# A change to a kernel

A Trainium2 kernel in raw Bass. Each change is traced through the code before it is run; then its result is given, and at the end why.

## The inputs

From the reference program:

~~~python
kernel_name = 'mk_decoder_preln_d2_seqx_r8_ee9d0e'
~~~

The reference program's inputs, by name, type and shape:

~~~text
x: float32 [2, 512, 128]
ctx_1024: float32 [2, 154, 128]
mask_BxSxS2_bk1: bool [2, 512, 154]
L0_attn_w_qkv: float32 [384, 128]
L0_attn_w_proj: float32 [128, 128]
L0_attn_q_norm_w: float32 [8]
L0_attn_k_norm_w: float32 [8]
L0_xattn_Wq: float32 [128, 1024]
L0_xattn_Wk: float32 [128, 1024]
L0_xattn_Wv: float32 [128, 1024]
L0_xattn_Wo: float32 [1024, 128]
L0_xattn_bo: float32 [128]
L0_ffn_ln1_w: float32 [128]
L0_ffn_c_attn_w: float32 [128, 384]
L0_ffn_c_proj_w: float32 [128, 128]
L0_ffn_ln2_w: float32 [128]
L0_ffn_router_w: float32 [128, 8]
L0_ffn_w1: float32 [128, 2048]
L0_ffn_w2: float32 [2048, 128]
L1_xattn_Wq: float32 [128, 128]
L1_xattn_bq: float32 [128]
L1_xattn_Wk: float32 [128, 128]
L1_xattn_bk: float32 [128]
L1_xattn_Wv: float32 [128, 128]
L1_xattn_bv: float32 [128]
L1_ffn_rw1: float32 [128, 128]
L1_ffn_rb1: float32 [128]
L1_ffn_rw2: float32 [128, 8]
L1_ffn_rb2: float32 [8]
L1_ffn_we1: float32 [8, 128, 512]
L1_ffn_be1: float32 [8, 512]
L1_ffn_we2: float32 [8, 512, 128]
L1_ffn_be2: float32 [8, 128]
~~~

## The kernel

This version passes the check below. Parts that the changes do not touch are left out, as marked.

~~~python
from contextlib import ExitStack
import concourse.bass as bass
from concourse import mybir
P = 128
NB = 2
NT = 4
TOK = NT * P
CTX = 154
REM = CTX - P
RP = 32
HC = CTX // 2
H = 16
HD = 8
# ... lines 14 to 17 left out
SLOT = 64
E = 8
# ... lines 20 to 26 left out
L1X_SCALE = P ** -0.5
ALU = mybir.AluOpType
ACT = mybir.ActivationFunctionType
FP = mybir.dt.float32
BF = mybir.dt.bfloat16
U8 = mybir.dt.uint8
AX = mybir.AxisListType.X
CHUNKS = [[(0, 0)], [(1, 0), (3, 384)], [(2, 0)]]
PT_AT = [0, TOK, 2 * TOK, TOK + 384]
C_ID, C_CAUSAL, C_CAUSALT, C_COS, C_SIN, C_TRI, C_END = 0, 128, 640, 768, 800, 832, 896
def decoder(nc, a, out):
    with ExitStack() as ctx:
        def sb(name, shape, dt=FP):
            return ctx.enter_context(nc.sbuf_tensor(name, shape, dt))
# ... lines 41 to 45 left out
        bank = [ctx.enter_context(nc.psum_tensor(f"bank{i}", [P, 512], FP)) for i in range(8)]
        con = sb("con", [P, C_END])
        ident = con[:, C_ID:C_ID + P]
# ... lines 49 to 60 left out
        ctxT = sb("ctxT", [P, NB * CTX])
        mask8 = sb("mask8", [P, NB * NT, CTX], U8)
        mask = sb("mask", [P, NB * NT, CTX])
        rows = sb("rows", [P, 4, P])
        bo, ln1_w, ln2_w, bv_row = (rows[:, i, :] for i in range(4))
        rb2 = sb("rb2", [P, E])
        cols = sb("cols", [P, 3 + E * F1])
        bq, bk, rb1, be1 = cols[:, 0:1], cols[:, 1:2], cols[:, 2:3], cols[:, 3:3 + E * F1]
        wq_l1 = sb("wq_l1", [P, 3, P])
# ... lines 70 to 82 left out
        zT = sb("zT", [P, NB, TOK])
# ... lines 84 to 99 left out
        slots = sb("slots", [P, 2, NT * H * SLOT], BF)
        qs, ks = (slots[:, i, :].rearrange("p (n c) -> p n c", c=SLOT) for i in range(2))
        v9 = sb("v9", [P, NT, H, 32])
        o_quad = sb("o_quad", [P, TOK])
        qkT = sb("qkT", [P, 3, 3 * TOK], BF)
        qmT = sb("qmT", [P, 2, TOK], BF)
        s_scr = sb("s_scr", [P, 2, TOK], BF)
        top = sb("top", [P, 2, NT, 2])
        pT = sb("pT", [P, 2, 2, 5 * TOK // 2])
        rsum = sb("rsum", [P, NT, 4])
        o_tok = sb("o_tok", [P, NT, P])
        oT = sb("oT", [P, TOK])
        kTx = sb("kTx", [P, NB, XC, CTX])
        wide = sb("wide", [P, 8, TOK])
        qTx = oxT = hT = wide
# ... lines 115 to 117 left out
        flat = pT[:].rearrange("p a h n -> p (a h n)")
        xpT = flat[:, 0:4 * TOK].rearrange("p (a h q) -> p a h q", a=2, h=2)
        xrT = flat[0:2 * RP, 4 * TOK:6 * TOK].rearrange("p (a q) -> p a q", a=2)
        xp = flat[:, 6 * TOK:6 * TOK + 8 * CTX].rearrange("p (a h k) -> p a h k", a=4, h=2)
        xq = o_quad[:, 0:8 * RP].rearrange("p (a h k) -> p a h k", a=4, h=2)
        xs = flat[:, 6 * TOK + 8 * CTX:6 * TOK + 12 * CTX].rearrange("p (a h k) -> p a h k", a=2, h=2)
        rT = sb("rT", [P, TOK])
        logit = sb("logit", [P, NT, E])
        g_max = sb("g_max", [P, NT])
        g_e = sb("g_e", [P, NT, E])
        g_cmp = sb("g_cmp", [P, NT * E, E])
        g_eq = sb("g_eq", [P, NT * E, E])
        g_rank = sb("g_rank", [P, NT * E])
# ... lines 131 to 155 stand in the diff
            ("x", x[:], a["x"].rearrange("b (t p) c -> p (b t) c", p=P)),
            ("con", con[:], a["con"]),
            ("att0", w_qkv[0][:], a["w_qkvT"]),
            ("qk_w", qk_w[:, 0, :], a["qn"].to_broadcast([P, HD])),
            ("qk_w", qk_w[:, 1, :], a["kn"].to_broadcast([P, HD])),
            ("ctx", ctxT[:], a["ctxT"]),
            ("wk_x", wk_x, a["xWk"]),
            ("wv_x", wv_x, a["xWv"]),
            ("l1kv", wq_l1[:], a["l1_wqkv"].rearrange("j p c -> p j c")),
            ("cols", cols[:], a["cols"]),
            ("rows", rows[:, 0, :], a["bo"].to_broadcast([P, P])),
            ("rows", rows[:, 1, :], a["ln1"].to_broadcast([P, P])),
            ("rows", rows[:, 2, :], a["ln2"].to_broadcast([P, P])),
            ("rows", rows[:, 3, :], a["bv"].to_broadcast([P, P])),
# ... lines 170 to 188 left out
        def loaded(eng, group):
            eng.wait_ge(sem(f"load_{group}"), group_size[group])
        x_stored = sem("x_stored")
        z_ready = sem("z_ready")
        x_added = sem("x_added")
# ... lines 194 to 200 left out
        def _(sp):
            for group, dst, src in loads:
                if group == "moe1":
                    sp.wait_ge(x_added, 4)
                sp.dma_start(dst, src).then_inc(sem(f"load_{group}"), 16)
            out_v = out.rearrange("b (t p) c -> p (b t) c", p=P)
            for b in range(NB):
                sp.wait_ge(x_added, 12 + b + 1)
                sp.dma_start(out_v[:, tiles(b), :], x[:, tiles(b), :]).then_inc(x_stored, 16)
            sp.wait_ge(x_stored, 16 * NB)
        @block.tensor
        def _(pe):
            mm, tr = nc.tensor.matmul, nc.tensor.transpose
            def context():
# ... lines 215 to 219 left out
                loaded(pe, "ctx")
                loaded(pe, "wk_x")
                for b in range(NB):
                    for c in range(XC):
                        o = start()
                        mm(o[:, 0:CTX], wk_x[:, c * P:c * P + P], ctxT[:, b * CTX:b * CTX + CTX],
# ... lines 226 to 254 left out
            def turn_z(s, b):
                pe.wait_ge(z_ready, 2 * s + b + 1)
# ... lines 257 to 259 left out
            def transpose_z(s, b):
                turn_z(s, b)
                pe.wait_ge(zT_ready, zt_index(s, b) + 1)
            def causal_attention(s, b):
# ... lines 264 to 267 left out
                if s == 2 or b == 1:
                    pe.wait_ge(x_added, 2 * s + b)
# ... lines 270 to 288 left out
                def turn_qm(u):
                    g = NP * b + u
                    pe.wait_ge(S("max_ready"), g + 1)
# ... lines 292 to 309 left out
                def scores(u, c):
                    g = NP * b + u
                    m = 6 * g + c
                    if m >= 3:
                        pe.wait_ge(S("pT_ready"), m - 2)
# ... lines 315 to 321 left out
                def values(u, j):
                    g = NP * b + u
                    if j == 0:
                        if u % 2 == 0 and g:
                            pe.wait_ge(S("o_done"), g // 2)
                        pe.wait_ge(S("pT_ready"), 6 * (g + 1))
# ... lines 328 to 332 left out
                    if j == NT - 1:
                        last.then_inc(S("o_full"), 1)
# ... lines 335 to 380 left out
            def cross_attention(b):
# ... lines 382 to 384 left out
                pe.wait_ge(x_added, 2 + b)
                for c in range(XC):
                    n = XC * b + c
                    if c >= 2:
                        pe.wait_ge(S("q_ready"), n - 1)
                    mm(bank[c % 2][:], wq_x[:, c * P:c * P + P], zT[:, b, :], start=True, stop=True)\
                        .then_inc(S("q_full"), 1)
                pe.wait_ge(S("q_ready"), XC * (b + 1))
                def scores(i):
# ... lines 394 to 401 left out
                    last.then_inc(S("s_full"), 1)
                def transposes(i):
# ... lines 404 to 406 left out
                    if g % 2 == 0 and g >= 4:
                        pe.wait_ge(S("pT_ready"), g // 2 - 1)
# ... lines 409 to 414 left out
                    if g % 2:
                        last.then_inc(S("pT_full"), 1)
                    last = tr(bank[6][0:2 * RP, t * P:t * P + P], xq[:, g % 4].rearrange("p h k -> p (h k)"), ident)
                    last.then_inc(S("rT_full"), 1)
                def values(c, part):
                    g = XC * b + c
                    if part == 0:
                        pe.wait_ge(S("pT_ready"), 2 * g + 2)
# ... lines 423 to 427 left out
                    else:
                        pe.wait_ge(S("rT_ready"), g + 1)
                        mm(bank[7][:], vr[:, b, c, :], xrT[:, g % 2, :], start=False, stop=True,
                           skip_group_check=True).then_inc(S("o_full"), 1)
# ... lines 432 to 448 left out
            def experts(s):
                n, fc = (0, F0) if s == 3 else (1, F1)
                S = lambda name: sem(f"m{s}_{name}")
                def router_input(b):
                    if s == 3:
                        return
                    mm(bank[0][:], rw1[:], zT[:, b, :], start=True, stop=True).then_inc(S("r_full"), 1)
                def logits(b):
# ... lines 457 to 460 left out
                    src, w = (zT[:, b, :], router) if s == 3 else (rT, rw2)
                    for t in range(NT):
                        last = mm(bank[1][:, t * E:t * E + E], src[:, t * P:t * P + P], w[:],
                                  start=True, stop=True)
                    last.then_inc(S("logit_full"), 1)
                def hidden(g):
                    b, e = divmod(g, E)
                    for c in range(fc):
# ... lines 469 to 472 left out
                        mm(bank[2 + m % 4][:], w1[n][:, f * P:f * P + P], zT[:, b, :],
                           start=True, stop=True).then_inc(S("h_full"), 1)
                def down(g):
# ... lines 476 to 479 left out
                    for t in range(NT):
                        for c in range(fc):
                            last = mm(bank[6 + g % 2][:, t * P:t * P + P],
# ... lines 483 to 485 left out
                def turn_gates(b):
                    pe.wait_ge(S("gate_ready"), b + 1)
                    for t in range(NT):
                        last = tr(bank[0][0:E, t * P:t * P + P], gate[:, b, t, :], ident)
                    last.then_inc(S("gT_full"), 1)
                def second_bias(b):
# ... lines 492 to 494 left out
                    else:
                        pe.wait_ge(x_added, 2 * s + b)
                    for t in range(NT):
                        last = mm(bank[1][:, t * P:t * P + P], gateT[:, t * P:t * P + P], be2[:],
                                  start=True, stop=True)
                    last.then_inc(S("be2_full"), 1)
                pe.wait_ge(x_added, 2 * s)
                transpose_z(s, 0)
                loaded(pe, "router" if s == 3 else "l1r")
                router_input(0)
                logits(0)
                loaded(pe, "moe0" if s == 3 else "moe1")
                for g in range(NB * E + 1):
# ... lines 508 to 510 left out
                        pe.wait_ge(zT_ready, zt_index(s, 1) + 1)
                        router_input(1)
                    if g:
                        down(g - 1)
                    if g == 0:
                        turn_z(s, 1)
                    if g == 1:
                        logits(1)
                    if s == 6 and g % E == BIAS_STEP and g < NB * E:
# ... lines 520 to 579 stand in the diff
            context()
            for b in range(NB):
                if b == 0:
                    pe.wait_ge(pre_done, PRE)
                causal_attention(0, b)
            for b in range(NB):
                cross_attention(b)
# ... lines 587 to 596 stand in the diff
            af = nc.scalar.activation
            own = sem("act_own")
            own_n = [0]
            def link(ins):
                own_n[0] += 1
                ins.then_inc(own, 1)
                act.wait_ge(own, own_n[0])
            norms = [0]
            def use_log_exp():
                nc.scalar.preload_act_table_set("natural_log_exp_and_others")
            def layer_norm():
                norms[0] += 1
                act.wait_ge(log_in, norms[0])
                link(af(ln_log[:], ln_var[:], ACT.Ln))
                af(ln_r0[:], ln_log[:], ACT.Exp, scale=-0.5).then_inc(log_out, 1)
            def copy_zT(s, b):
                act.wait_ge(zT_full, zt_index(s, b) + 1)
                nc.scalar.copy(zT[:, b, :], bank[0][:]).then_inc(zT_ready, 1)
            def context():
                i = 0
                for b in range(NB):
                    for c in range(XC):
                        i += 1
                        act.wait_ge(pre_full, i)
                        nc.scalar.copy(kTx[:, b, c, :], bank[(i - 1) % 4][:, 0:CTX]).then_inc(pre_done, 1)
                act.wait_ge(setup, 1)
                for b in range(NB):
                    for w in range(2):
                        i += 1
                        act.wait_ge(pre_full, i)
                        nc.scalar.copy(vx[:, b, 8 * w:8 * w + 8, :],
# ... lines 628 to 631 left out
                    for h in range(2):
                        r = slice(RP * h, RP * h + REM)
                        last = nc.scalar.copy(vr[r, b, :, XD * h:XD * h + XD],
                                              bank[(i - 1) % 4][r, :].rearrange("p (c d) -> p c d", d=XD))
                    last.then_inc(pre_done, 1)
                loaded(act, "cols")
                for b in range(NB):
                    i += 1
                    act.wait_ge(pre_full, i)
                    af(k1T[:, b, :], bank[(i - 1) % 4][:, 0:CTX], ACT.Identity, bias=bk).then_inc(pre_done, 1)
                    for h in range(2):
                        i += 1
                        act.wait_ge(pre_full, i)
                        nc.scalar.copy(v1[:, b, h, :], bank[(i - 1) % 4][0:HC, 0:P]).then_inc(pre_done, 1)
            def causal_attention(s, b):
                S = lambda name: sem(f"a{s}_{name}")
                copy_zT(s, b)
                for t in range(2):
# ... lines 650 to 652 left out
                    af(qk[:, 0, rows_t, :], src[:, 0], ACT.Copy, scale=1.0 if s == 0 else SELF_SCALE)
                    nc.scalar.copy(qk[:, 1, rows_t, :], src[:, 1])
                    nc.scalar.copy(v9[:, t, :, 0:HD], src[:, 2]).then_inc(S("qk_copied"), 1)
                if s == 0:
                    act.wait_ge(S("rms_in"), b + 1)
                    link(af(rms_l[:], rms_v[:], ACT.Ln))
                    af(rms_0[:], rms_l[:], ACT.Exp, scale=-0.5).then_inc(S("rms_out"), 1)
                act.wait_ge(S("qk_ready"), b + 1)
                n = NT * H
                def parts(i, dst, at, times):
                    src = (qk[:, i] if at == 0 else rest[:, i]).unsqueeze(2).to_broadcast([P, n, times, HD])
                    return nc.scalar.copy(dst[:, :, at:at + times * HD].rearrange("p n (r d) -> p n r d", r=times), src)
# ... lines 665 to 680 left out
                def copy_qmT(u):
                    g = NP * b + u
                    act.wait_ge(S("qm_full"), g + 1)
                    nc.scalar.copy(qmT[:, g % 2, :], bank[0][:].bitcast(BF)[:, 0:TOK]).then_inc(S("qm_turned"), 1)
# ... lines 685 to 688 left out
                for u in range(NP):
                    g = NP * b + u
                    if g >= 2:
                        act.wait_ge(S("o_full"), g - 1)
                    for c in range(6):
# ... lines 694 to 696 left out
                        af(pT[:, g % 2, c // 3, at:at + w], bank[4 + m % 3][:, 0:w], ACT.Exp)\
                            .then_inc(S("pT_ready"), 1)
# ... lines 699 to 703 left out
                nc.scalar.copy(oT[:, :], bank[0][:]).then_inc(S("oT_ready"), 1)
            def cross_attention(b):
                S = lambda name: sem(f"x_{name}")
                copy_zT(1, b)
                for c in range(XC):
                    act.wait_ge(S("q_full"), XC * b + c + 1)
                    nc.scalar.copy(qTx[:, c, :], bank[c % 2][:]).then_inc(S("q_ready"), 1)
                n = XC * NT
                def exps(i):
# ... lines 713 to 716 left out
                    for hh in range(2):
                        last = af(xp[:, g % 4, hh, 0:CTX], xs[:, g % 2, hh, :], ACT.Exp,
                                  bias=xneg[:, g % 2, hh:hh + 1], scale=-1.0,
                                  accum_out=xsum[:, g % 4, hh:hh + 1])
                    last.then_inc(S("p_ready"), 1)
                def copy_pT(k):
                    g = n // 2 * b + k
                    act.wait_ge(S("pT_full"), g + 1)
                    if g >= 4:
                        act.wait_ge(S("o_full"), g // 2 - 1)
                    at = g % 2 * 2 * P
                    nc.scalar.copy(xpT[:, g // 2 % 2, :, at:at + 2 * P].rearrange("p h (t q) -> p t h q", t=2),
                                   bank[4 + g % 2][:].rearrange("p (t h q) -> p t h q", t=2, h=2))\
                        .then_inc(S("pT_ready"), 1)
# ... lines 731 to 735 left out
            def experts(s):
                fc = F0 if s == 3 else F1
                S = lambda name: sem(f"m{s}_{name}")
                def router_input(b):
                    if s == 6:
                        act.wait_ge(S("r_full"), b + 1)
                        af(rT[:], bank[0][:], ACT.Silu, bias=rb1).then_inc(S("r_ready"), 1)
                def exp_logits(b):
                    act.wait_ge(S("gate_in"), b + 1)
                    af(g_e[:], logit[:], ACT.Exp).then_inc(S("gate_out"), 1)
                copy_zT(s, 0)
                router_input(0)
                exp_logits(0)
                for g in range(NB * E):
                    for c in range(fc):
# ... lines 751 to 755 left out
                        if s == 3:
                            ins = af(hT[:, m % 8, :], bank[2 + m % 4][:], ACT.Gelu)
                        else:
                            ins = af(hT[:, m % 8, :], bank[2 + m % 4][:], ACT.Silu, bias=be1[:, f:f + 1])
                        ins.then_inc(S("h_ready"), 1)
                    if g == 0:
                        copy_zT(s, 1)
                    if g == 1:
                        router_input(1)
                    if g == 2:
                        exp_logits(1)
                    if s == 6 and g % E == BIAS_STEP:
                        act.wait_ge(S("gT_full"), g // E + 1)
                        nc.scalar.copy(gateT[:], bank[0][0:E, :]).then_inc(S("gT_ready"), 1)
                    if s == 3 and g == E + 1:
                        use_log_exp()
                        layer_norm()
# ... lines 773 to 817 stand in the diff
            context()
            def batches(s, stage):
                for b in range(NB):
                    stage(b)
                    layer_norm()
                    if s == 1:
                        layer_norm()
            batches(0, lambda b: causal_attention(0, b))
# ... lines 826 to 833 stand in the diff
            for hh in range(2):
                other = slice(SLOT * (1 - hh), SLOT * (1 - hh) + SLOT)
                last = nc.gpsimd.memset(qkT[other, :, (1 + hh) * TOK:(2 + hh) * TOK], 0.0)
            last.then_inc(sem("zeroed"), 1)
            for g in range(NB * XC * NT):
                pool.wait_ge(sem("x_rs_ready"), g + 1)
                nc.gpsimd.tensor_tensor(xq[:, g % 4, :, 0:REM], xp[:, g % 4, :, P:CTX],
                                        xrs[:, g % 4, :].unsqueeze(2).to_broadcast([P, 2, REM]), ALU.mult)
                p = xp[:, g % 4, :, 0:P]
                nc.gpsimd.tensor_tensor(p, p, xrs[:, g % 4, :].unsqueeze(2).to_broadcast([P, 2, P]), ALU.mult)\
                    .then_inc(sem("x_p_normed"), 1)
        @block.vector
        def _(dve):
            v = nc.vector
            own = sem("dve_own")
            own_n = [0]
            def link(ins):
                own_n[0] += 1
                ins.then_inc(own, 1)
                dve.wait_ge(own, own_n[0])
            norms = [0]
            def inverse_root(r, r0, var, tmp):
                link(v.tensor_tensor(tmp, r0, r0, ALU.mult))
                link(v.tensor_tensor(tmp, tmp, var, ALU.mult))
                link(v.tensor_scalar(tmp, tmp, -0.5, 1.5, ALU.mult, ALU.add))
                link(v.tensor_tensor(r, r0, tmp, ALU.mult))
            def layer_norm(b, src, dst, weight=None, done=None):
                norms[0] += 1
                for t in range(NT):
                    ins = v.bn_stats(ln_stats[:, t, :], src[:, NT * b + t, :])
                link(ins)
                for t in range(NT):
                    ins = v.bn_aggr(ln_mv[:, t, :], ln_stats[:, t, :])
                link(ins)
                v.tensor_scalar(ln_var[:], ln_mv[:, :, 1], EPS_LN, None, ALU.add).then_inc(log_in, 1)
                dve.wait_ge(log_out, norms[0])
                dve.wait_ge(log_in, norms[0])
                inverse_root(ln_r[:], ln_r0[:], ln_var[:], ln_t[:])
                for t in range(NT):
                    ins = v.tensor_scalar(dst[:, NT * b + t, :], src[:, NT * b + t, :], ln_mv[:, t, 0:1],
                                          ln_r[:, t:t + 1], ALU.subtract, ALU.mult)
                if weight is not None:
                    link(ins)
                    d = dst[:, tiles(b), :]
                    ins = v.tensor_tensor(d, d, weight.unsqueeze(1).to_broadcast([P, NT, P]), ALU.mult)
                if done is None:
                    link(ins)
                else:
                    ins.then_inc(done, 1)
            def next_input(s, b):
                if s == 2:
                    loaded(dve, "rows")
                    layer_norm(b, x, y)
                    layer_norm(b, y, z, ln1_w, done=z_ready)
                elif s == 3:
                    layer_norm(b, y, z, ln2_w, done=z_ready)
                else:
                    layer_norm(b, x, z, done=z_ready)
            def make_constants():
                loaded(dve, "con")
                v.tensor_copy(ident_bf[:], ident)
# ... lines 895 to 901 left out
                loaded(dve, "qk_w")
# ... lines 903 to 912 left out
            def causal_attention(s, b):
                S = lambda name: sem(f"a{s}_{name}")
                for t in range(2, NT):
# ... lines 916 to 921 left out
                    ins = v.tensor_copy(v9[:, t, :, 0:HD], src[:, 2])
                ins.then_inc(S("v_ready"), 1)
# ... lines 924 to 962 left out
                def maximum(n_item):
# ... lines 964 to 978 left out
                    v.scalar_tensor_tensor(q_t[:, :, :, TERM * HD + 1], top[:, g % 2], -1.0,
                                           q_t[:, :, :, TERM * HD], ALU.mult, ALU.subtract)\
                        .then_inc(S("max_ready"), 1)
                def copy_quad(k):
                    dve.wait_ge(S("o_full"), NP * b + 2 * k + 2)
                    v.tensor_copy(o_quad[:], bank[7][:]).then_inc(S("quad_ready"), 1)
                def outputs(k):
# ... lines 986 to 989 left out
                    v.tensor_tensor(dst, o[:, :, :, 0:HD], rsum[:].unsqueeze(3).to_broadcast([P, NT, 4, HD]),
                                    ALU.mult).then_inc(S("o_done"), 1)
# ... lines 992 to 1007 left out
                v.tensor_tensor(dst[:, tiles(b), :], dst[:, tiles(b), :],
                                bank[7][:].rearrange("p (t c) -> p t c", t=NT), ALU.add).then_inc(x_added, 1)
                dve.wait_ge(x_added, 2 * s + b + 1)
            def cross_attention(b):
# ... lines 1012 to 1017 left out
                def maxima(i):
                    g = n * b + i
                    t = i % NT
                    dve.wait_ge(S("s_full"), g + 1)
                    if g >= 2:
                        dve.wait_ge(S("p_ready"), g - 1)
                    for hh in range(2):
                        ins = v.tensor_tensor_reduce(xs[:, g % 2, hh, :], bank[2 * (g % 2) + hh][:, 0:CTX],
                                                     mask[:, NT * b + t, :], -X_SCALE, -LOWEST, ALU.add,
                                                     ALU.min, xneg[:, g % 2, hh:hh + 1])
                    ins.then_inc(S("max_done"), 1)
                def invert(i):
                    g = n * b + i
                    dve.wait_ge(S("p_ready"), g + 1)
                    v.reciprocal(xrs[:, g % 4, :], xsum[:, g % 4, :]).then_inc(S("rs_ready"), 1)
                def copy_rT(c):
                    g = XC * b + c
                    dve.wait_ge(S("rT_full"), NT * (g + 1))
                    if g >= 2:
                        dve.wait_ge(S("o_full"), g - 1)
                    v.tensor_copy(xrT[:, g % 2, :], bank[6][0:2 * RP, :]).then_inc(S("rT_ready"), 1)
                def copy_oT(c):
                    g = XC * b + c
                    dve.wait_ge(S("o_full"), g + 1)
# ... lines 1042 to 1053 left out
                xb = x[:, tiles(b), :]
                loaded(dve, "rows")
                link(v.tensor_tensor(xb, xb, bo.unsqueeze(1).to_broadcast([P, NT, P]), ALU.add))
                dve.wait_ge(S("proj_full"), b + 1)
                v.tensor_tensor(xb, xb, bank[7][:].rearrange("p (t c) -> p t c", t=NT), ALU.add)\
                    .then_inc(x_added, 1)
                dve.wait_ge(x_added, 2 + b + 1)
            def gate_logits(s, b):
# ... lines 1062 to 1066 left out
                else:
                    loaded(dve, "l1r")
                    link(v.tensor_tensor(logit[:], src, rb2[:].unsqueeze(1).to_broadcast([P, NT, E]), ALU.add))
                link(v.tensor_reduce(g_max[:], logit[:], AX, ALU.max))
                v.tensor_tensor(logit[:], logit[:], g_max[:].unsqueeze(2).to_broadcast([P, NT, E]), ALU.subtract)\
                    .then_inc(S("gate_in"), 1)
            def gates(s, b):
# ... lines 1074 to 1076 left out
                if s == 3:
                    link(v.tensor_reduce(g_sum[:], g_e[:], AX, ALU.add))
                    link(v.reciprocal(g_sum[:], g_sum[:]))
                    link(v.tensor_tensor(g_e[:], g_e[:], g_sum[:].unsqueeze(2).to_broadcast([P, NT, E]), ALU.mult))
                by = g_e if s == 3 else logit
                for t in range(NT):
# ... lines 1083 to 1087 left out
                    ins = v.tensor_tensor(ge, ge, tri, ALU.mult)
                link(ins)
                link(v.tensor_tensor(g_cmp[:], g_cmp[:], g_eq[:], ALU.add))
                link(v.tensor_reduce(g_rank[:], g_cmp[:], AX, ALU.add))
                ge = g_e[:].rearrange("p t e -> p (t e)")
                link(v.scalar_tensor_tensor(ge, g_rank[:], 1.5, ge, ALU.is_lt, ALU.mult))
                link(v.tensor_reduce(g_sum[:], g_e[:], AX, ALU.add))
                link(v.reciprocal(g_sum[:], g_sum[:]))
                v.tensor_tensor(gate[:, b], g_e[:], g_sum[:].unsqueeze(2).to_broadcast([P, NT, E]), ALU.mult)\
                    .then_inc(S("gate_ready"), 1)
                dve.wait_ge(S("gate_ready"), b + 1)
            def experts(s):
# ... lines 1100 to 1104 left out
                for g in range(NB * E):
                    b, e = divmod(g, E)
                    dve.wait_ge(S("e_full"), g + 1)
                    for t in range(NT):
                        dst = total[:, NT * b + t, :]
                        ins = v.scalar_tensor_tensor(dst, bank[6 + g % 2][:, t * P:t * P + P], gate[:, b, t, e:e + 1],
                                                     dst, ALU.mult, ALU.add)
                    ins.then_inc(S("e_done"), 1)
                    dve.wait_ge(S("e_done"), g + 1)
                    if g == 1:
                        gates(s, 1)
                    if e < E - 1:
                        continue
                    tb, xb = total[:, tiles(b), :], x[:, tiles(b), :]
                    if s == 6:
                        dve.wait_ge(S("be2_full"), b + 1)
                        link(v.tensor_tensor(tb, tb, bank[1][:].rearrange("p (t c) -> p t c", t=NT), ALU.add))
                    v.tensor_tensor(xb, xb, tb, ALU.add).then_inc(x_added, 1)
# ... lines 1123 to 1183 stand in the diff
                    next_input(s + 1, b)
            batches(0, lambda b: causal_attention(0, b))
# ... lines 1186 to 1193 stand in the diff
VALUES_AFTER_ODD = ((), (), (0,), (1,), (2,), (3,))
BIAS_STEP = 4
def zt_index(s, b):
    return 2 * s + b - (2 if s > 4 else 0)
def kernel(**inputs):
    import numpy as np
    import concourse.bacc as bacc
    from concourse.bass_utils import run_bass_kernel_spmd
    def arr(name):
# ... lines 1203 to 1206 left out
    con[:, C_CAUSAL + TOK - P:C_CAUSAL + TOK] = np.where(r[None, :] <= r[:, None], 0.0, -3.0e38)
    con[:, C_CAUSALT:C_CAUSALT + P] = np.where(r[:, None] <= r[None, :], 0.0, -3.0e38)
    freqs = np.float32(32.0) ** (-np.arange(0, HD, 2, dtype=np.float32) / np.float32(HD))
    ang = np.arange(TOK, dtype=np.float32)[:, None] * freqs[None, :].astype(np.float32)
# ... lines 1211 to 1218 left out
    ins = {
        "x": arr("x"), "con": con, "w_qkvT": arr("L0_attn_w_qkv").T, "w_projT": arr("L0_attn_w_proj").T,
        "qn": arr("L0_attn_q_norm_w").reshape(1, HD), "kn": arr("L0_attn_k_norm_w").reshape(1, HD),
        "ctxT": arr("ctx_1024").reshape(NB * CTX, P).T, "xWq": arr("L0_xattn_Wq"), "xWk": arr("L0_xattn_Wk"),
# ... lines 1223 to 1234 left out
    for name, value in ins.items():
# ... lines 1236 to 1239 left out
    out = nc.dram_tensor("out_x", (NB, TOK, P), FP, kind="ExternalOutput").ap()
# ... lines 1241 to 1243 left out
~~~

## The check

Each version is built for the chip and then run in the instruction-level simulator with its race detector on. The run must end, and the outputs must be finite and agree with the reference within bounds. A version can fail by a data race, a semaphore race, a deadlock, NaN or inf, wrong values, a read of memory that it has not written, or a refusal by the build. The simulator fills memory that was never written with NaN and refuses most reads of bytes that still belong to an earlier tile. The race detector takes semaphore waits and drains, with what follows from them, as order. Queue order serves between TensorE's matmuls and transposes, except in the row-tile case below; on another engine it does not order a compute instruction's write after an earlier compute instruction's read, whatever the distance. It also counts as data races, when nothing orders them, two engines on one PSUM bank and 32-partition quadrant, reads included; two matmuls from different row tiles of one tiling mode into one bank and quadrant; and two Pool instructions in which different Q7 cores both read or both write the same 16 partitions, the cores being counted from each operand's start partition. A wait on an engine's compute instruction covers its earlier compute instructions. Most reads of SBUF or PSUM bytes last written under another tensor's name are refused, padding included.

## Change 1, to the kernel above

~~~diff
--- before.py
+++ after.py
@@ -131,25 +131,17 @@
         g_sum = sb("g_sum", [P, NT])
         gate = sb("gate", [P, NB, NT, E])
         gateT = sb("gateT", [E, TOK])
-        a_max = sb("a_max", [P, NT])
-        a_e = wide[:, 0, :].rearrange("p (t c) -> p t c", t=NT)
-        a_sum = sb("a_sum", [P, NT])
-        a_log = sb("a_log", [P, NT])
-        a_nb = sb("a_nb", [P, NT])
-        a_p = wide[:, 1, :].rearrange("p (t c) -> p t c", t=NT)
-        a_lp = wide[:, 2, :].rearrange("p (t c) -> p t c", t=NT)
-        a_scr = wide[:, 3, :].rearrange("p (t c) -> p t c", t=NT)
-        a_ent = sb("a_ent", [P, NT])
-        a_nent = sb("a_nent", [P, NT])
-        a_pT = wide[:, 4, :]
-        a_lpT = wide[:, 5, :]
-        b_p, b_pT = (slots[:, i, :].bitcast(FP).rearrange("p (t k) -> p t k", t=NT) for i in range(2))
-        b_sum = sb("b_sum", [P, NT])
-        b_rs = sb("b_rs", [P, NT])
+        a_max, a_sum, a_log, a_nb, a_ent, a_nent, b_sum, b_rs, c_max, c_neg = (
+            sb(name, [P, NB, NT]) for name in ("a_max", "a_sum", "a_log", "a_nb", "a_ent", "a_nent",
+                                               "b_sum", "b_rs", "c_max", "c_neg"))
+        a_p, a_lp = ([wide[:, 4 * b + i, :].rearrange("p (t c) -> p t c", t=NT) for b in range(NB)] for i in range(2))
+        a_pT, a_lpT = ([wide[:, 4 * b + i, :] for b in range(NB)] for i in (2, 3))
+        a_scr = [flat[:, (8 + b) * TOK:(9 + b) * TOK].rearrange("p (t c) -> p t c", t=NT) for b in range(NB)]
+        b_p, b_pT = ([slots[:, i, :].bitcast(FP).rearrange("p (t k) -> p t k", t=NT),
+                      flat[:, 4 * i * TOK:4 * (i + 1) * TOK].rearrange("p (t k) -> p t k", t=NT)] for i in range(2))
+        q1T = [oT[:], o_tok[:].rearrange("p t c -> p (t c)")]
         k1T = sb("k1T", [P, NB, CTX])
         v1 = sb("v1", [HC, NB, 2, P])
-        c_max = sb("c_max", [P, NT])
-        c_neg = sb("c_neg", [P, NT])
         def tiles(b):
             return slice(NT * b, NT * b + NT)
         loads = [
@@ -520,60 +512,71 @@
                         turn_gates(g // E)
                     if s == 6 and g % E == BIAS_STEP + 1 and g < NB * E:
                         second_bias(g // E)
-            def divergence_attention(b):
+            def divergence_attention():
                 S = lambda name: sem(f"d_{name}")
-                pe.wait_ge(x_added, 8 + b)
-                pe.wait_ge(S("p_ready"), NT * (b + 1))
-                for t in range(NT):
-                    last = tr(bank[0][:, t * P:t * P + P], a_p[:, t, :], ident)
-                last.then_inc(S("t_full"), 1)
-                pe.wait_ge(S("lp_ready"), NT * (b + 1))
-                for t in range(NT):
-                    last = tr(bank[1][:, t * P:t * P + P], a_lp[:, t, :], ident)
-                last.then_inc(S("t_full"), 1)
-                pe.wait_ge(S("t_ready"), 2 * (b + 1))
-                for t in range(NT):
-                    mm(bank[2 + t][:], a_pT[:, t * P:t * P + P], a_lpT, start=True, stop=True)\
-                        .then_inc(S("s_full"), 1)
-                for t in range(NT):
-                    pe.wait_ge(S("e_ready"), NT * b + t + 1)
-                    g = NT * b + t
-                    if t >= 2:
-                        pe.wait_ge(S("eT_ready"), g - 1)
-                    for j in range(NT):
-                        last = tr(bank[t % 2][:, j * P:j * P + P], b_p[:, t, j * P:j * P + P], ident)
-                    last.then_inc(S("eT_full"), 1)
-                for t in range(NT):
-                    pe.wait_ge(S("eT_ready"), NT * b + t + 1)
-                    for j in range(NT):
-                        last = mm(bank[7][:, t * P:t * P + P], b_pT[:, t, j * P:j * P + P],
-                                  z[:, NT * b + j, :], start=(j == 0), stop=(j == NT - 1))
-                last.then_inc(S("o_full"), 1)
-            def cross_attention_1(b):
+                pe.wait_ge(x_added, 8)
+                own = [(bank[0], bank[1]), (bank[6], bank[7])]
+                for b in range(NB):
+                    pe.wait_ge(S("p_ready"), NT * (b + 1))
+                    for t in range(NT):
+                        last = tr(own[b][0][:, t * P:t * P + P], a_p[b][:, t, :], ident)
+                    last.then_inc(S("t_full"), 1)
+                    pe.wait_ge(S("lp_ready"), NT * (b + 1))
+                    for t in range(NT):
+                        last = tr(own[b][1][:, t * P:t * P + P], a_lp[b][:, t, :], ident)
+                    last.then_inc(S("t_full"), 1)
+                for b in range(NB):
+                    pe.wait_ge(S("t_ready"), 2 * (b + 1))
+                    for t in range(NT):
+                        if b:
+                            pe.wait_ge(S("e_ready"), NT * (b - 1) + t + 1)
+                        mm(bank[2 + t][:], a_pT[b][:, t * P:t * P + P], a_lpT[b], start=True, stop=True)\
+                            .then_inc(S("s_full"), 1)
+                for b in range(NB):
+                    for t in range(NT):
+                        g = NT * b + t
+                        pe.wait_ge(S("e_ready"), g + 1)
+                        if t >= 2:
+                            pe.wait_ge(S("eT_ready"), g - 1)
+                        for j in range(NT):
+                            last = tr(own[b][t % 2][:, j * P:j * P + P], b_p[b][:, t, j * P:j * P + P], ident)
+                        last.then_inc(S("eT_full"), 1)
+                for b in range(NB):
+                    pe.wait_ge(S("eT_ready"), NT * (b + 1))
+                    for t in range(NT):
+                        for j in range(NT):
+                            last = mm(own[b][0][:, t * P:t * P + P], b_pT[b][:, t, j * P:j * P + P],
+                                      z[:, NT * b + j, :], start=(j == 0), stop=(j == NT - 1))
+                    last.then_inc(S("o_full"), 1)
+            def cross_attention_1():
                 S = lambda name: sem(f"c_{name}")
-                transpose_z(5, b)
-                pe.wait_ge(x_added, 10 + b)
-                mm(bank[1][:], wq_l1[:, 0, :], zT[:, b, :], start=True, stop=True).then_inc(S("q_full"), 1)
-                pe.wait_ge(S("q_ready"), b + 1)
-                for t in range(NT):
-                    last = mm(bank[2 + t // 2][:, t % 2 * CTX:t % 2 * CTX + CTX], oT[:, t * P:t * P + P],
-                              k1T[:, b, :], start=True, stop=True)
-                last.then_inc(S("s_full"), 1)
-                for t in range(NT):
-                    pe.wait_ge(S("p_ready"), NT * b + t + 1)
-                    o = bank[4 + t // 2]
-                    for h in range(2):
-                        k = 2 * (t % 2) + h
-                        last = tr(o[0:HC, k * P:k * P + P], b_p[:, t, h * HC:h * HC + HC], ident)
-                    if t % 2:
+                for b in range(NB):
+                    transpose_z(5, b)
+                    pe.wait_ge(x_added, 8 + b + 1)
+                    mm(bank[6 if b else 1][:], wq_l1[:, 0, :], zT[:, b, :], start=True, stop=True)\
+                        .then_inc(S("q_full"), 1)
+                    pe.wait_ge(S("q_ready"), b + 1)
+                    for t in range(NT):
+                        last = mm(bank[2 + 2 * b + t // 2][:, t % 2 * CTX:t % 2 * CTX + CTX],
+                                  q1T[b][:, t * P:t * P + P], k1T[:, b, :], start=True, stop=True)
+                    last.then_inc(S("s_full"), 1)
+                for b in range(NB):
+                    for i in range(2):
+                        pe.wait_ge(S("p_ready"), NT * b + 2 * i + 2)
+                        for k in range(NT):
+                            t, h = 2 * i + k // 2, k % 2
+                            last = tr(bank[2 + 2 * b + i][0:HC, k * P:k * P + P],
+                                      b_p[b][:, t, h * HC:h * HC + HC], ident)
                         last.then_inc(S("pT_full"), 1)
-                pe.wait_ge(S("pT_ready"), 2 * (b + 1))
-                for t in range(NT):
-                    for h in range(2):
-                        k = 2 * (t % 2) + h
-                        last = mm(bank[7][:, t * P:t * P + P], b_pT[0:HC, t // 2, k * P:k * P + P],
-                                  v1[:, b, h, :], start=(h == 0), stop=(h == 1))
-                last.then_inc(S("o_full"), 1)
+                for b in range(NB):
+                    pe.wait_ge(S("pT_ready"), 2 * (b + 1))
+                    for t in range(NT):
+                        for h in range(2):
+                            k = 2 * (t % 2) + h
+                            last = mm(bank[1 if b else 7][:, t * P:t * P + P],
+                                      b_pT[b][0:HC, t // 2, k * P:k * P + P],
+                                      v1[:, b, h, :], start=(h == 0), stop=(h == 1))
+                    last.then_inc(S("o_full"), 1)
             pe.wait_ge(setup, 1)
             pe.wait_ge(sem("zeroed"), 1)
             loaded(pe, "con")
@@ -587,10 +590,8 @@
             for b in range(NB):
                 causal_attention(2, b)
             experts(3)
-            for b in range(NB):
-                divergence_attention(b)
-            for b in range(NB):
-                cross_attention_1(b)
+            divergence_attention()
+            cross_attention_1()
             experts(6)
         @block.scalar
         def _(act):
@@ -773,45 +774,55 @@
                 if s == 3:
                     use_log_exp()
                     layer_norm()
-            def divergence_attention(b):
+            def divergence_attention():
                 S = lambda name: sem(f"d_{name}")
-                act.wait_ge(S("max_ready"), b + 1)
-                for t in range(NT):
-                    ins = af(a_e[:, t, :], z[:, NT * b + t, :], ACT.Exp, bias=a_max[:, t:t + 1],
-                             accum_out=a_sum[:, t:t + 1])
-                link(ins)
-                af(a_log[:], a_sum[:], ACT.Ln).then_inc(S("log_ready"), 1)
-                act.wait_ge(S("nb_ready"), b + 1)
-                if b:
-                    act.wait_ge(S("t_full"), 2 * b)
-                for t in range(NT):
-                    af(a_p[:, t, :], z[:, NT * b + t, :], ACT.Exp, bias=a_nb[:, t:t + 1])\
-                        .then_inc(S("p_ready"), 1)
-                act.wait_ge(S("t_full"), 2 * b + 1)
-                nc.scalar.copy(a_pT, bank[0][:]).then_inc(S("t_ready"), 1)
-                act.wait_ge(S("t_full"), 2 * b + 2)
-                nc.scalar.copy(a_lpT, bank[1][:]).then_inc(S("t_ready"), 1)
-                act.wait_ge(S("ent_ready"), b + 1)
-                for t in range(NT):
-                    act.wait_ge(S("s_full"), NT * b + t + 1)
-                    af(b_p[:, t, :], bank[2 + t][:], ACT.Exp, bias=a_nent[:, t:t + 1],
-                       accum_out=b_sum[:, t:t + 1]).then_inc(S("e_ready"), 1)
-                for t in range(NT):
-                    act.wait_ge(S("eT_full"), NT * b + t + 1)
-                    nc.scalar.copy(b_pT[:, t, :], bank[t % 2][:]).then_inc(S("eT_ready"), 1)
-            def cross_attention_1(b):
+                for b in range(NB):
+                    act.wait_ge(S("max_ready"), b + 1)
+                    for t in range(NT):
+                        ins = af(a_scr[b][:, t, :], z[:, NT * b + t, :], ACT.Exp, bias=a_max[:, b, t:t + 1],
+                                 accum_out=a_sum[:, b, t:t + 1])
+                    link(ins)
+                    af(a_log[:, b, :], a_sum[:, b, :], ACT.Ln).then_inc(S("log_ready"), 1)
+                for b in range(NB):
+                    act.wait_ge(S("nb_ready"), b + 1)
+                    for t in range(NT):
+                        af(a_p[b][:, t, :], z[:, NT * b + t, :], ACT.Exp, bias=a_nb[:, b, t:t + 1])\
+                            .then_inc(S("p_ready"), 1)
+                for b in range(NB):
+                    act.wait_ge(S("t_full"), 2 * b + 1)
+                    nc.scalar.copy(a_pT[b], bank[6 if b else 0][:]).then_inc(S("t_ready"), 1)
+                    act.wait_ge(S("t_full"), 2 * b + 2)
+                    nc.scalar.copy(a_lpT[b], bank[7 if b else 1][:]).then_inc(S("t_ready"), 1)
+                for b in range(NB):
+                    act.wait_ge(S("ent_ready"), b + 1)
+                    for t in range(NT):
+                        act.wait_ge(S("s_full"), NT * b + t + 1)
+                        af(b_p[b][:, t, :], bank[2 + t][:], ACT.Exp, bias=a_nent[:, b, t:t + 1],
+                           accum_out=b_sum[:, b, t:t + 1]).then_inc(S("e_ready"), 1)
+                for b in range(NB):
+                    for t in range(NT):
+                        act.wait_ge(S("eT_full"), NT * b + t + 1)
+                        nc.scalar.copy(b_pT[b][:, t, :], bank[6 * b + t % 2][:]).then_inc(S("eT_ready"), 1)
+            def cross_attention_1():
                 S = lambda name: sem(f"c_{name}")
-                copy_zT(5, b)
-                act.wait_ge(S("q_full"), b + 1)
-                af(oT[:, :], bank[1][:], ACT.Identity, bias=bq).then_inc(S("q_ready"), 1)
-                act.wait_ge(S("neg_ready"), b + 1)
-                for t in range(NT):
-                    af(b_p[:, t, 0:CTX], bank[2 + t // 2][:, t % 2 * CTX:t % 2 * CTX + CTX], ACT.Exp,
-                       bias=c_neg[:, t:t + 1], scale=L1X_SCALE, accum_out=b_sum[:, t:t + 1])\
-                        .then_inc(S("p_ready"), 1)
-                for i in range(2):
-                    act.wait_ge(S("pT_full"), 2 * b + i + 1)
-                    nc.scalar.copy(b_pT[0:HC, i, :], bank[4 + i][0:HC, :]).then_inc(S("pT_ready"), 1)
+                def queries(b):
+                    copy_zT(5, b)
+                    act.wait_ge(S("q_full"), b + 1)
+                    af(q1T[b], bank[6 if b else 1][:], ACT.Identity, bias=bq).then_inc(S("q_ready"), 1)
+                queries(0)
+                layer_norm()
+                for b in range(NB):
+                    if b:
+                        queries(1)
+                    act.wait_ge(S("neg_ready"), b + 1)
+                    for t in range(NT):
+                        af(b_p[b][:, t, 0:CTX], bank[2 + 2 * b + t // 2][:, t % 2 * CTX:t % 2 * CTX + CTX], ACT.Exp,
+                           bias=c_neg[:, b, t:t + 1], scale=L1X_SCALE, accum_out=b_sum[:, b, t:t + 1])\
+                            .then_inc(S("p_ready"), 1)
+                for b in range(NB):
+                    for i in range(2):
+                        act.wait_ge(S("pT_full"), 2 * b + i + 1)
+                        nc.scalar.copy(b_pT[b][0:HC, i, :], bank[2 + 2 * b + i][0:HC, :]).then_inc(S("pT_ready"), 1)
             use_log_exp()
             layer_norm()
             layer_norm()
@@ -826,8 +837,11 @@
             batches(1, cross_attention)
             batches(2, lambda b: causal_attention(2, b))
             experts(3)
-            batches(4, divergence_attention)
-            batches(5, cross_attention_1)
+            divergence_attention()
+            layer_norm()
+            cross_attention_1()
+            layer_norm()
+            layer_norm()
             experts(6)
         @block.gpsimd
         def _(pool):
@@ -1123,61 +1137,68 @@
                     dve.wait_ge(x_added, 2 * s + b + 1)
                     if s == 3:
                         next_input(4, b)
-            def divergence_attention(b):
+            def divergence_attention():
                 S = lambda name: sem(f"d_{name}")
-                zb = z[:, tiles(b), :]
-                v.tensor_reduce(a_max[:], zb, AX, ALU.max, negate=True).then_inc(S("max_ready"), 1)
-                dve.wait_ge(S("max_ready"), b + 1)
-                dve.wait_ge(S("log_ready"), b + 1)
-                v.tensor_tensor(a_nb[:], a_max[:], a_log[:], ALU.subtract).then_inc(S("nb_ready"), 1)
-                dve.wait_ge(S("nb_ready"), b + 1)
-                if b:
-                    dve.wait_ge(S("t_full"), 2 * b)
-                for t in range(NT):
-                    v.tensor_scalar(a_lp[:, t, :], z[:, NT * b + t, :], a_nb[:, t:t + 1], None, ALU.add)\
-                        .then_inc(S("lp_ready"), 1)
-                dve.wait_ge(S("lp_ready"), NT * (b + 1))
-                dve.wait_ge(S("p_ready"), NT * (b + 1))
-                for t in range(NT):
-                    ins = v.tensor_tensor_reduce(a_scr[:, t, :], a_p[:, t, :], a_lp[:, t, :], 1.0, 0.0, ALU.mult,
-                                                 ALU.add, a_ent[:, t:t + 1])
-                link(ins)
-                v.tensor_scalar(a_nent[:], a_ent[:], -1.0, None, ALU.mult).then_inc(S("ent_ready"), 1)
-                dve.wait_ge(S("e_ready"), NT * (b + 1))
-                link(v.reciprocal(b_rs[:], b_sum[:]))
-                dve.wait_ge(S("o_full"), b + 1)
+                for b in range(NB):
+                    dve.wait_ge(z_ready, 8 + b + 1)
+                    v.tensor_reduce(a_max[:, b, :], z[:, tiles(b), :], AX, ALU.max, negate=True)\
+                        .then_inc(S("max_ready"), 1)
+                for b in range(NB):
+                    dve.wait_ge(S("max_ready"), b + 1)
+                    dve.wait_ge(S("log_ready"), b + 1)
+                    v.tensor_tensor(a_nb[:, b, :], a_max[:, b, :], a_log[:, b, :], ALU.subtract)\
+                        .then_inc(S("nb_ready"), 1)
+                    dve.wait_ge(S("nb_ready"), b + 1)
+                    for t in range(NT):
+                        v.tensor_scalar(a_lp[b][:, t, :], z[:, NT * b + t, :], a_nb[:, b, t:t + 1], None, ALU.add)\
+                            .then_inc(S("lp_ready"), 1)
+                for b in range(NB):
+                    dve.wait_ge(S("lp_ready"), NT * (b + 1))
+                    dve.wait_ge(S("p_ready"), NT * (b + 1))
+                    for t in range(NT):
+                        ins = v.tensor_tensor_reduce(a_scr[b][:, t, :], a_p[b][:, t, :], a_lp[b][:, t, :], 1.0, 0.0,
+                                                     ALU.mult, ALU.add, a_ent[:, b, t:t + 1])
+                    link(ins)
+                    v.tensor_scalar(a_nent[:, b, :], a_ent[:, b, :], -1.0, None, ALU.mult)\
+                        .then_inc(S("ent_ready"), 1)
+                for b in range(NB):
+                    dve.wait_ge(S("e_ready"), NT * (b + 1))
+                    link(v.reciprocal(b_rs[:, b, :], b_sum[:, b, :]))
+                for b in range(NB):
+                    add_normed(4, b, S("o_full"), bank[6 if b else 0])
+            def add_normed(s, b, full, o):
+                dve.wait_ge(full, b + 1)
                 for t in range(NT):
                     xt = x[:, NT * b + t, :]
-                    ins = v.scalar_tensor_tensor(xt, bank[7][:, t * P:t * P + P], b_rs[:, t:t + 1], xt,
+                    ins = v.scalar_tensor_tensor(xt, o[:, t * P:t * P + P], b_rs[:, b, t:t + 1], xt,
                                                  ALU.mult, ALU.add)
                 ins.then_inc(x_added, 1)
-                dve.wait_ge(x_added, 8 + b + 1)
-            def cross_attention_1(b):
+                dve.wait_ge(x_added, 2 * s + b + 1)
+                next_input(s + 1, b)
+            def cross_attention_1():
                 S = lambda name: sem(f"c_{name}")
-                if b == 0:
-                    for bb in range(NB):
-                        for h in range(2):
-                            link(v.tensor_tensor(v1[:, bb, h, :], v1[:, bb, h, :], bv_row[0:HC, :], ALU.add))
-                dve.wait_ge(S("s_full"), b + 1)
-                for i in range(2):
-                    ins = v.tensor_reduce(c_max[:, 2 * i:2 * i + 2],
-                                          bank[2 + i][:, 0:2 * CTX].rearrange("p (t k) -> p t k", t=2), AX, ALU.max)
-                link(ins)
-                v.tensor_scalar(c_neg[:], c_max[:], -L1X_SCALE, None, ALU.mult).then_inc(S("neg_ready"), 1)
-                dve.wait_ge(S("p_ready"), NT * (b + 1))
-                link(v.reciprocal(b_rs[:], b_sum[:]))
-                dve.wait_ge(S("o_full"), b + 1)
-                for t in range(NT):
-                    xt = x[:, NT * b + t, :]
-                    ins = v.scalar_tensor_tensor(xt, bank[7][:, t * P:t * P + P], b_rs[:, t:t + 1], xt,
-                                                 ALU.mult, ALU.add)
-                ins.then_inc(x_added, 1)
-                dve.wait_ge(x_added, 10 + b + 1)
+                for b in range(NB):
+                    dve.wait_ge(S("s_full"), b + 1)
+                    for i in range(2):
+                        ins = v.tensor_reduce(c_max[:, b, 2 * i:2 * i + 2], bank[2 + 2 * b + i][:, 0:2 * CTX]
+                                              .rearrange("p (t k) -> p t k", t=2), AX, ALU.max)
+                    link(ins)
+                    v.tensor_scalar(c_neg[:, b, :], c_max[:, b, :], -L1X_SCALE, None, ALU.mult)\
+                        .then_inc(S("neg_ready"), 1)
+                for b in range(NB):
+                    dve.wait_ge(S("p_ready"), NT * (b + 1))
+                    link(v.reciprocal(b_rs[:, b, :], b_sum[:, b, :]))
+                for b in range(NB):
+                    add_normed(5, b, S("o_full"), bank[1 if b else 7])
             loaded(dve, "x")
             for b in range(NB):
                 next_input(0, b)
             make_constants()
             dve.wait_ge(pre_done, PRE)
+            loaded(dve, "rows")
+            for b in range(NB):
+                for h in range(2):
+                    link(v.tensor_tensor(v1[:, b, h, :], v1[:, b, h, :], bv_row[0:HC, :], ALU.add))
             def batches(s, stage):
                 for b in range(NB):
                     stage(b)
@@ -1186,8 +1207,8 @@
             batches(1, cross_attention)
             batches(2, lambda b: causal_attention(2, b))
             experts(3)
-            batches(4, divergence_attention)
-            batches(5, cross_attention_1)
+            divergence_attention()
+            cross_attention_1()
             experts(6)
 PRE = NB * (XC + 3 + 3)
 VALUES_AFTER_EVEN = ((), (), (), (0,), (1,), (2, 3))
~~~

### Trace

1. Hunks, in order.
 - Allocations: ten statistics become [P, NB, NT]. a_p, a_lp, a_pT, a_lpT are per-batch slices of `wide`; a_scr sits in `flat`; b_p and b_pT are split between `slots` and `flat`; q1T is oT and o_tok.
 - TensorE: both stages are phase-major over b. Divergence uses banks 0, 1, 6, 7 and 2 to 5; cross uses 0 for the z transposes, then 1, 6, 2 to 5 and 7.
 - TensorE calls: one call per stage.
 - ScalarE: the same regrouping, `layer_norm()` calls placed by hand.
 - VectorE: the same, with `add_normed` carrying `next_input`; the v1 bias moves to the start.

2. Extents. `wide[:, 4 * b + i, :]` gives 0,1 and 4,5 for a_p/a_lp, then 2,3 and 6,7 for the transposes: eight distinct slices. `flat` holds 2·2·1280 = 5120 words. b_p[1] takes 0:2048, b_pT[1] 2048:4096, a_scr 4096:4608 and 4608:5120, ending exactly at the edge. `slots[:, i, :]` is 4096 bf16, or 2048 fp32, so the [4, 512] view fits. Ten names match ten tuple targets. Growth is 16 bytes a partition for each of ten tensors, so no sum is needed. Each view keeps its tensor's name, and every region is written before its read.

3. Could the new homes still be in use? `wide` was hT. VectorE passes every `e_full` of experts(3) before `max_ready`, and ScalarE's first write waits on `max_ready`. `flat` was pT, read by TensorE in stage 2, ahead of those same matmuls. VectorE's `a_lp` write stands after the same waits. For a_scr, ScalarE writes it first; VectorE's overwrite follows `log_ready` b+1, which follows `link(ins)`. That write-after-write is ordered.

4. z and its count. Stages 0 to 3 give z_ready 8, and next_input(4, b) gives 9 and 10; `dve.wait_ge(z_ready, 8 + b + 1)` asks exactly these. ScalarE's read of z follows `max_ready`, so it is covered.

5. Divergence on three queues. VectorE issues max 1, 2; ScalarE issues log 1, 2; VectorE issues nb and lp for b=0, then b=1; ScalarE issues p 1..8. TensorE waits p_ready 4 and lp_ready 4 (t_full 1, 2), then 8 and 8 (3, 4). ScalarE copies from banks 0, 1, 6, 7 in that order, giving t_ready 1..4. Entropy waits p_ready 4 and 8, both issued already. No wait points forward.

6. Do b=1 scores overwrite banks 2 to 5 too early? For b=1, `pe.wait_ge(S("e_ready"), NT * (b - 1) + t + 1)` asks 1, 2, 3, 4, each the ScalarE read of bank 2+t for b=0. ScalarE's e for g=4 wants s_full 5, whose matmul needs t_ready 4, given ahead of every e, and of the e_ready counts only 1. This gives no race and no cycle.

7. Turning b_p. g=0 uses bank 0, read earlier under t_ready 1, and TensorE has waited 4. g=2 asks eT_ready 1; g=4 uses bank 6 (t_ready 3); g=6 asks eT_ready 5, the copy of g=4. ScalarE reads `bank[6 * b + t % 2]`: 0,1,0,1,6,7,6,7, matching `own`. ScalarE reaches these copies after e_ready 8, which needs s_full 8, already issued by TensorE. The final products go to bank 0 after eT_ready 4 and bank 6 after 8, so the copies are finished.

8. VectorE adds: `bank[6 if b else 0]` matches. next_input(5, 0) rewrites z of b=0 after o_full 1, when its matmul readers are done; z of b=1 waits for o_full 2. A same-queue write after read is not free here: on VectorE, queue order does not order a compute instruction's write after an earlier compute instruction's read. The next `bn_aggr` rewrites ln_mv after `dve.wait_ge(x_added, 10)`, an instruction later than the earlier reads, so that wait covers them.

9. Logarithm handshakes. After experts(3) VectorE asks for two norms at stage 5 and two at stage 6. ScalarE gives one after divergence, one after `queries(0)`, and two after cross. Does the middle one stall? queries(0) needs zT and q of b=0; TensorE needs z_ready 11, given by the first norm, and x_added 9. VectorE then meets o_full 2 and asks for the second norm as ScalarE arrives. TensorE's b=1 wait for z_ready 12 follows. ScalarE's neg_ready 1 comes from VectorE after both adds; queries(1) then needs only TensorE. The order closes.

10. Cross banks. Bank 0 for the b=0 z transposes: z_ready 11 follows x_added 9, so VectorE's read is over. For b=1, `transpose_z(5, 0)` has already waited for ScalarE's copy. q of b=0 goes to bank 1 (eT_ready 8 passed); q of b=1 to bank 6 after x_added 10, VectorE's last read there. Scores take banks 2,3 and 4,5, free since e_ready 8.

11. Do probability transposes overwrite live scores? Bank 2 is rewritten after p_ready 2, when t=0 and t=1 are consumed; bank 3 after 4; bank 4 after 6; bank 5 after 8. VectorE's maxima read the same banks, but `neg_ready` follows their link and precedes the exponentials. The PSUM page of the Trainium skill makes any two engines on one bank and quadrant a collision; here the neighbours use different banks. Outputs go to bank 7 (eT_ready 8) and bank 1 (q_ready 1). VectorE reads 7, then 1, matching.

12. Shared statistics. b_sum[:, b] is rewritten by ScalarE after neg_ready, itself after the linked reciprocal. b_rs is rewritten after x_added 10, covering its readers. q1T[1] reuses o_tok, whose stage-2 readers precede the x_added chain. k, h and b_pT indices agree between copy and product, with HC = 77 rows.

13. v1 bias. Before it stand `dve.wait_ge(pre_done, PRE)`, which counts both v1 copies per batch, and `loaded(dve, "rows")`. The rows loads are listed early, and SP stalls only for "moe1". If an unprinted load order put moe1 first this would hang, but rows stands in the printed part, before the omitted entries. TensorE's v1 reads come far later, behind VectorE waits.

14. Hand-off to experts(6): x_added reaches 12 as `pe.wait_ge(x_added, 2 * s)` asks; z_ready 13 follows bank reads of 7; bank 1's read ends at 12; bank 6's q read ended at q_ready 2. zt_index(5, b) stays 8 and 9.

15. Weighing: no fault was found. The riskiest access is the b=1 score matmul into banks 2 to 5 while ScalarE drains b=0; the `e_ready` line in step 6 closes it. The forecast is a pass, with residual doubt in omitted helper lines.

Verdict before the run: it passes the check (chance of passing: 87 in 100).

### Result

The version passed the check.

## Why change 1 passed

A near version failed with a data race:

~~~text
RaceCondition: Single-core race (core 0)
READ(z) without proper synchronization with prior op WRITE(z) which is DVE instruction #1406, but this READ is only synchronized with DVE instructions through #1405.
Prior Instruction I-8086 : DVE TensorScalarPtr wait:S[dve_own]>=202 out=[dt.float32@z_set+512:[[1024, 128], [1, 128]]] in=[dt.float32@x_set+512:[[1024, 128], [1, 128]], dt.float32@ln_mv_set:[[8, 128], [1, 1]], dt.float32@ln_r_set:[[4, 128], [1, 1]]] op0=AluOpType.subtract reverse0=False op1=AluOpType.mult reverse1=False apply_transpose=False is_tensor_scalar_addr=False is_scalar_tensor_tensor=False is_tensor_tensor_scan=False negate_second_output=False 
[cut]
~~~

From that version to this one:

~~~diff
--- before.py
+++ after.py
@@ -1141,4 +1141,5 @@
                 S = lambda name: sem(f"d_{name}")
                 for b in range(NB):
+                    dve.wait_ge(z_ready, 8 + b + 1)
                     v.tensor_reduce(a_max[:, b, :], z[:, tiles(b), :], AX, ALU.max, negate=True)\
                         .then_inc(S("max_ready"), 1)
~~~

The weakest place is the new loop at the head of VectorE's `divergence_attention`. Batch 1's layer norm from `next_input(4, 1)` is the last thing VectorE does in `experts(3)`. Its four `tensor_scalar` writes of `z` increment `z_ready` only on the last. The `tensor_reduce` calls of both batches now follow back to back. `dve.wait_ge(z_ready, 8 + b + 1)` asks 10 for b=1, which `next_input(4, 1)` supplies, and a wait on an engine's compute instruction covers its earlier compute instructions.

The near version lacks only that line. Its message names a WRITE of `z` at offset 512, which is 4·128, tile 0 of batch 1. The READ is synchronized only through #1405, while the write is #1406. The reader is not named; it is likely the batch 1 `tensor_reduce`.

The rule follows from the message and the one-line repair: VectorE queue order does not make a same-engine read after a write safe. The Trainium skill's VectorE page agrees, saying that the DRAIN does not either.

The passing kernel before the change had no `z_ready` wait here. There batch 1's reduction came after all of `divergence_attention(0)`, whose `dve.wait_ge(S("max_ready"), b + 1)` waits on an instruction issued after those writes. Regrouping moved that wait behind both reductions. The chip outcome of either version is not run.

The trace in hindsight. The forecast was right. Step 4 holds the deciding line: it quotes `dve.wait_ge(z_ready, 8 + b + 1)` and counts 9 and 10 correctly, but treats only the count and ScalarE's read, not VectorE's own read of `z` right after its writes. Step 8 states the same-queue hazard only for a write after a read, on `ln_mv`, not for a read after a write. Step 15 names the score matmul into banks 2 to 5 as riskiest; the near run shows a failure at `z`. Step 13 leans on load entries partly left out. The pass settles that doubt and the bank reuse of steps 6, 7, 10 and 11 for the simulator.

To carry over. When per-batch stages are regrouped phase by phase, check every VectorE read of a tensor that VectorE has just written: waits in the earlier batch's work may have been its only ordering, so a wait that covers the write, for example on the writer's semaphore or on a later compute instruction of VectorE, or an explicit drain must now stand before it.
